# A change to a kernel

A Trainium2 kernel in Tile. Each change is traced through the code before it is run; then its result is given, and at the end why.

## The inputs

From the reference program:

~~~python
kernel_name = 'mk_conv_seq_d2_conv_nchw512_da11cf'
def setup_inputs(seed: int = 0):
    np.random.seed(seed)
    _w = jnp.asarray
    def _rec_inputs():
        import jax
        import jax.numpy as jnp
        _gk = jax.random.key(seed)
        x = -0.0002928 + 1 * jax.random.normal(jax.random.fold_in(_gk, 1), (8, 512, 32, 32), jnp.float32)
        return x
    x = _rec_inputs()
    def _L0_conv_setup():
        import jax, jax.numpy as jnp
        import numpy as np
        import math
        C = 512
        NUM_HEADS = 8
        HEAD_DIM = C // NUM_HEADS
        GROUPS = 8
        EPS = 1e-05
        key = jax.random.key(seed)
        ks = jax.random.split(key, 7)
        B, H, W = (8, 32, 32)
        x = jax.random.normal(ks[0], (B, C, H, W), dtype=jnp.float32)
        gn_scale = jax.random.normal(ks[1], (C,), dtype=jnp.float32) * 0.02 + 1.0
        gn_bias = jax.random.normal(ks[2], (C,), dtype=jnp.float32) * 0.02
        qkv_w = jax.random.normal(ks[3], (3 * C, C), dtype=jnp.float32) / math.sqrt(C)
        qkv_b = jax.random.normal(ks[4], (3 * C,), dtype=jnp.float32) * 0.02
        proj_w = jax.random.normal(ks[5], (C, C), dtype=jnp.float32) / math.sqrt(C)
        proj_b = jax.random.normal(ks[6], (C,), dtype=jnp.float32) * 0.02
        return {'x': x, 'gn_scale': gn_scale, 'gn_bias': gn_bias, 'qkv_w': qkv_w, 'qkv_b': qkv_b, 'proj_w': proj_w, 'proj_b': proj_b}
    _L0_conv_all = _L0_conv_setup()
    _L0_conv_in = {k: v for k, v in _L0_conv_all.items() if k in ('gn_scale', 'gn_bias', 'qkv_w', 'qkv_b', 'proj_w', 'proj_b', )}
    del _L0_conv_all
    def _L1_conv_setup():
        import jax, jax.numpy as jnp
        import numpy as np
        NUM_HEADS = 8
        NUM_GROUPS = 32
        EPS = 1e-05
        key = jax.random.key(seed)
        ks = jax.random.split(key, 7)
        B, C, H, W = (8, 512, 32, 32)
        x = jax.random.normal(ks[0], (B, C, H, W), dtype=jnp.float32)
        gn_w = jnp.ones((C,), dtype=jnp.float32)
        gn_b = jnp.zeros((C,), dtype=jnp.float32)
        qkv_w = jax.random.normal(ks[1], (3 * C, C), dtype=jnp.float32) * (1.0 / np.sqrt(C))
        qkv_b = jnp.zeros((3 * C,), dtype=jnp.float32)
        proj_w = jax.random.normal(ks[2], (C, C), dtype=jnp.float32) * (1.0 / np.sqrt(C))
        proj_b = jnp.zeros((C,), dtype=jnp.float32)
        return {'x': x, 'gn_w': gn_w, 'gn_b': gn_b, 'qkv_w': qkv_w, 'qkv_b': qkv_b, 'proj_w': proj_w, 'proj_b': proj_b}
    _L1_conv_all = _L1_conv_setup()
    _L1_conv_in = {k: v for k, v in _L1_conv_all.items() if k in ('gn_w', 'gn_b', 'qkv_w', 'qkv_b', 'proj_w', 'proj_b', )}
    del _L1_conv_all
    return {
        "x": x,
        "L0_conv_gn_scale": _L0_conv_in["gn_scale"],
        "L0_conv_gn_bias": _L0_conv_in["gn_bias"],
        "L0_conv_qkv_w": _L0_conv_in["qkv_w"],
        "L0_conv_qkv_b": _L0_conv_in["qkv_b"],
        "L0_conv_proj_w": _L0_conv_in["proj_w"],
        "L0_conv_proj_b": _L0_conv_in["proj_b"],
        "L1_conv_gn_w": _L1_conv_in["gn_w"],
        "L1_conv_gn_b": _L1_conv_in["gn_b"],
        "L1_conv_qkv_w": _L1_conv_in["qkv_w"],
        "L1_conv_qkv_b": _L1_conv_in["qkv_b"],
        "L1_conv_proj_w": _L1_conv_in["proj_w"],
        "L1_conv_proj_b": _L1_conv_in["proj_b"],
    }
~~~

## The kernel

This version passes the check below. Parts that the changes do not touch are left out, as marked.

~~~python
import math
from collections import deque
from contextlib import ExitStack
from functools import partial
import concourse.bass as bass
import concourse.tile as tile
from concourse import mybir
from concourse.bass import ts
from concourse.masks import make_identity
F32 = mybir.dt.float32
I32 = mybir.dt.int32
AF = mybir.ActivationFunctionType
ALU = mybir.AluOpType
AX = mybir.AxisListType
DEP = mybir.DependencyInfo(mybir.DependencyClass.Sync, mybir.DependencyReason.DATA)
P = 128
HEADS = 8
EPS = 1e-5
GROUPS = (8, 32)
GAMMA, BETA, QB, KB, VB, PB = range(6)
SUM_MIN, SUM_MAX = 2.0**-20, 2.0**60
def name_of(i):
    return getattr(i, "ins", i).name
def fast_path(ctx, tc, x, qkv_wT, proj_wT, vecs, groups, out, flag):
    nc = tc.nc
    B, C, N = x.shape
    CC = C // P
    D = C // HEADS
    NT = N // P
    FD = 512
    NH = N // FD
    H = P // 2
    FD2 = FD // 2
    BL = 32
    SCALE = 1.0 / math.sqrt(D)
    assert D == H and C == FD
    def pool(name, bufs, **kw):
        return ctx.enter_context(tc.tile_pool(name=name, bufs=bufs, **kw))
    const = pool("const", 1)
    wpool = pool("wpool", 1)
    xnpool = pool("xnpool", 1)
    aopool = pool("aopool", CC)
    vpool = pool("vpool", 1)
    qkpool = pool("qkpool", CC)
    ppool = pool("ppool", 4)
    accpool = pool("accpool", 2)
    tpool = pool("tpool", 1)
    tmppool = pool("tmppool", 2)
    trpool = pool("trpool", 2)
    rbpool = pool("rbpool", 2)
    small = pool("small", 2)
    ps = pool("ps", 1, space=bass.MemoryType.PSUM)
    dram = pool("dram", 2, space=bass.MemoryType.DRAM)
    mids = pool("mids", 1, space=bass.MemoryType.DRAM)
    sbank = [ps.tile([P, 2, FD], F32, tag=f"s{i}", name=f"s{i}") for i in range(2)]
    apair = [ps.tile([P, 2, FD], F32, tag=f"a{i}", name=f"a{i}") for i in range(2)]
    abank = [apair[i // 2][:, i % 2, :] for i in range(4)]
    turns = [t[:, i, :] for i in range(2) for t in (*sbank, *apair)]
    vec = const.tile([P, 2, 6, CC], F32, name="vec")
    gmat = const.tile([P, 2, P], F32, name="gmat")
    ones = const.tile([P, H], F32, name="ones")
    half = const.tile([P, CC], F32, name="half")
    okay = const.tile([P, 2 * BL], F32, name="okay")
    asum = const.tile([P, 2 * B * CC], F32, name="asum")
    mid = [mids.tile([C, N], F32, tag=f"mid{b}", name=f"mid{b}") for b in range(B)]
    units = [(l, b) for l in range(2) for b in range(B)]
    def gate(*insts):
        n = nc.tensor.nop(nofuse=True)
        n = getattr(n, "ins", n)
        for i in insts:
            tc.add_manual_dep(n, name_of(i), DEP, reason="tiles of the PE run independently")
    def load_x(u, tiles):
        l, b = units[u]
        src = x[b] if l == 0 else mid[b]
        for c in range(CC):
            nc.sync.dma_start(tiles[c], src[c * P : (c + 1) * P, :])
    def load_xn(u):
        t = xnpool.tile([P, CC, N], F32, tag="xn", name=f"xn_{u}")
        load_x(u, [t[:, c, :] for c in range(CC)])
        return t
    def load_res(u):
        tiles = [ppool.tile([P, N], F32, tag="p", name=f"x_{u}_{c}") for c in range(CC)]
        load_x(u, tiles)
        return tiles
    def load_weights(l):
        mats = []
        src = qkv_wT[l].rearrange("(c p) o -> p c o", p=P)
        for i in range(3):
            a = wpool.tile([P, CC, C], F32, tag=f"w{i}", name=f"w{i}_{l}")
            nc.sync.dma_start(a, src[:, :, i * C : (i + 1) * C])
            mats.append(a)
        return mats
    def mix_weights(l, mats, engine):
        lefts, parts = [], []
        add, sub = engine.tensor_add, engine.tensor_sub
        for i, a in enumerate(mats):
            a11, a12 = a[:, :2, :FD2], a[:, 2:, :FD2]
            a21, a22 = a[:, :2, FD2:], a[:, 2:, FD2:]
            s1, s2, s4 = (
                wpool.tile([P, 2, FD2], F32, tag=f"s{k}w{i}", name=f"s{k}w{i}_{l}")
                for k in (1, 2, 4)
            )
            parts += [
                partial(add, s1, a21, a22), partial(sub, s2, s1, a11),
                partial(sub, a21, a11, a21), partial(sub, s4, a12, s2),
            ]
            lefts.append({1: a11, 2: a12, 3: s4, 4: a22, 5: s1, 6: s2, 7: a21})
        return lefts, parts
    def mix_x(u, xn):
        b11, b12 = xn[:, :2, :FD], xn[:, :2, FD:]
        b21, b22 = xn[:, 2:, :FD], xn[:, 2:, FD:]
        t1, t2, t4 = (
            tpool.tile([P, 2, FD], F32, tag=f"t{k}", name=f"t{k}_{u}") for k in (1, 2, 4)
        )
        sub = nc.vector.tensor_sub
        parts = (
            lambda: sub(t1, b12, b11), lambda: sub(t2, b22, t1),
            lambda: sub(t4, b21, t2), lambda: sub(b12, b22, b12),
        )
        return {1: b11, 2: b21, 3: b22, 4: t4, 5: t1, 6: t2, 7: b12}, parts
    def load_proj(l):
        w = wpool.tile([P, CC, C], F32, tag="wproj", name=f"wproj_{l}")
        nc.sync.dma_start(w, proj_wT[l].rearrange("(c p) o -> p c o", p=P))
        return w
    def norm_parts(u, xs):
        l, _ = units[u]
        st = {}
        def work(name):
            return small.tile([P, CC], F32, tag=name, name=f"{name}_{u}")
        def stats(c, h):
            if c == 0 and h == 0:
                st["stats"] = small.tile([P, CC, NH, 6], F32, tag="stats", name=f"stats_{u}")
                st["mv"] = small.tile([P, CC, 2], F32, tag="mv", name=f"mv_{u}")
            nc.vector.bn_stats(st["stats"][:, c, h, :], xs[:, c, ts(h, FD)])
        def aggregate():
            for c in range(CC):
                st["last"] = nc.vector.bn_aggr(
                    st["mv"][:, c, :], st["stats"][:, c, :, :].rearrange("p h s -> p (h s)")
                )
        def grouped(bank, rhs, *after):
            gate(*after)
            for r in range(2):
                rows = slice(r * H, (r + 1) * H)
                nc.tensor.matmul(
                    bank[rows, :CC], gmat[rows, l, rows], rhs[rows], start=True, stop=True
                )
        def means(bank, *after):
            grouped(bank, st["mv"][:, :, 0], st["last"], *after)
            mean = st["mean"] = work("mean")
            nc.vector.tensor_copy(mean, bank[:, :CC])
            d = work("d")
            nc.vector.tensor_sub(d, st["mv"][:, :, 0], mean)
            d2 = work("d2")
            nc.vector.tensor_mul(d2, d, d)
            e = st["e"] = work("e")
            st["last"] = nc.vector.tensor_add(e, d2, st["mv"][:, :, 1])
        def variances(bank, *after):
            grouped(bank, st["e"], st["last"], *after)
            var = st["var"] = work("var")
            st["last"] = nc.vector.tensor_scalar_add(var, bank[:, :CC], EPS)
            y = st["y"] = work("y")
            nc.gpsimd.tensor_tensor(y, var, half, ALU.pow)
        def scales():
            y, var = st["y"], st["var"]
            y2 = work("y2")
            nc.vector.tensor_mul(y2, y, y)
            w = work("w")
            nc.vector.tensor_mul(w, y2, var)
            h = work("h")
            nc.vector.tensor_scalar(h, w, -0.5, 1.5, ALU.mult, ALU.add)
            rstd = work("rstd")
            nc.vector.tensor_mul(rstd, y, h)
            st["scale"] = work("scale")
            nc.vector.tensor_mul(st["scale"], rstd, vec[:, l, GAMMA, :])
            ms = work("ms")
            nc.vector.tensor_mul(ms, st["mean"], st["scale"])
            st["shift"] = work("shift")
            nc.vector.tensor_sub(st["shift"], vec[:, l, BETA, :], ms)
        def apply(c, h):
            cols = xs[:, c, ts(h, FD)]
            nc.scalar.activation(
                cols, cols, AF.Identity,
                bias=st["shift"][:, c : c + 1], scale=st["scale"][:, c : c + 1],
            )
        def apply_now(c):
            nc.vector.tensor_scalar(
                xs[:, c, :], xs[:, c, :], st["scale"][:, c : c + 1], st["shift"][:, c : c + 1],
                ALU.mult, ALU.add,
            )
        return st, stats, aggregate, means, variances, scales, apply, apply_now
    def norm_now(u, xs, between):
        _, stats, aggregate, means, variances, scales, apply, apply_now = norm_parts(u, xs)
        for c in range(CC):
            for h in range(NH):
                stats(c, h)
        aggregate()
        means(abank[0])
        variances(abank[2])
        for part in between:
            part()
        scales()
        for c in range(2):
            apply_now(c)
        for c in range(2, CC):
            for h in range(NH):
                apply(c, h)
    class Unit:
        pass
    def blocks(name, left, right, tokens, c11, others, done):
        bx, by, bz = apair[0], sbank[0], sbank[1]
        def products(bank, k, start, stop):
            a, b = left[k], right[k]
            for i in range(4 if tokens else 2):
                if tokens:
                    dst = bank[:, i // 2, (i % 2) * FD2 : (i % 2 + 1) * FD2]
                else:
                    dst = bank[:, i, :]
                for c in range(2):
                    at, moving = (b, a) if tokens else (a, b)
                    nc.tensor.matmul(
                        dst, at[:, c, ts(i, P)], moving[:, c, :],
                        start=start and c == 0 and not (tokens and i % 2),
                        stop=stop and c == 1, skip_group_check=True,
                    )
            done()
        def work(pool, tag, k):
            return pool.tile([P, 2, FD], F32, tag=tag, name=f"{k}_{name}")
        products(bx, 1, True, False)
        p1 = work(accpool, "acc", "p1")
        nc.scalar.copy(p1, bx)
        products(by, 6, True, False)
        u2 = work(trpool, "tr", "u2")
        nc.vector.tensor_add(u2, by, p1)
        products(bx, 2, False, True)
        c11(bx)
        products(by, 7, False, False)
        u3 = work(ppool, "p", "u3")
        nc.vector.tensor_add(u3, by, p1)
        products(bz, 5, True, False)
        others(1, 1, bz, u3)
        products(by, 4, False, True)
        others(1, 0, by, p1)
        products(bz, 3, False, True)
        others(0, 1, bz, u2)
    def projections(w, rest):
        u = w.u
        l, _ = units[u]
        w.last = {"q": [], "k": [], "v": []}
        g = 0
        def done():
            nonlocal g
            g += 1
            for part in rest.get(g, ()):
                part()
        for sel, bias in (("q", QB), ("k", KB)):
            tiles = [
                qkpool.tile([P, N], F32, tag=sel, name=f"{sel}_{u}_{pr}") for pr in range(CC)
            ]
            def c11(bank):
                for i in range(2):
                    w.last[sel].append(
                        nc.scalar.activation(
                            tiles[i][:, :FD], bank[:, i, :], AF.Identity,
                            bias=vec[:, l, bias, i : i + 1],
                        )
                    )
            def others(r, h, bank, more):
                for i in range(2):
                    pr = 2 * r + i
                    w.last[sel].append(
                        nc.vector.scalar_tensor_tensor(
                            tiles[pr][:, ts(h, FD)], bank[:, i, :], vec[:, l, bias, pr : pr + 1],
                            more[:, i, :], ALU.add, ALU.add,
                        )
                    )
            left = w.lefts["qk".index(sel)]
            blocks(f"{sel}_{u}", left, w.right, False, c11, others, done)
            setattr(w, sel, tiles)
        w.v = vpool.tile([P, NT, C], F32, tag="v", name=f"v_{u}")
        def of_tokens(t):
            return t.rearrange("p a (b o) -> p (a b) o", b=2)
        def v11(bank):
            w.last["v"].append(nc.scalar.copy(w.v[:, : NT // 2, :FD2], of_tokens(bank)))
        def v_others(r, h, bank, more):
            w.last["v"].append(
                nc.vector.tensor_add(
                    w.v[:, ts(h, NT // 2), ts(r, FD2)], of_tokens(bank), of_tokens(more)
                )
            )
        blocks(f"v_{u}", w.lefts[2], w.right, True, v11, v_others, done)
    def project(w, after):
        l, b = units[w.u]
        dst = mid[b] if l == 0 else out[b]
        g = 0
        for o in range(CC):
            for h in range(NH):
                bank = turns[2 + g % 2 + 4 * (g // 2 % 2)]
                for c in range(CC):
                    nc.tensor.matmul(
                        bank,
                        w.wproj[:, c, ts(o, P)],
                        w.ao[c][:, ts(h, FD)],
                        start=(c == 0),
                        stop=(c == CC - 1),
                    )
                cols = w.res[o][:, ts(h, FD)]
                w.evac = nc.vector.scalar_tensor_tensor(
                    cols, bank, vec[:, l, PB, o : o + 1], cols, ALU.add, ALU.add
                )
                after(g)
                g += 1
            nc.sync.dma_start(dst[o * P : (o + 1) * P, :], w.res[o])
    def project_last(w, rest):
        l, b = units[w.u]
        dst = mid[b] if l == 0 else out[b]
        def products(g, c):
            o, h = divmod(g, NH)
            nc.tensor.matmul(
                turns[g], w.wproj[:, c, ts(o, P)], w.ao[c][:, ts(h, FD)],
                start=(c == 0), stop=(c == CC - 1),
            )
        for g in range(CC * NH):
            for c in range(CC - 1):
                products(g, c)
        for part in rest:
            part()
        for g in range(CC * NH):
            o, h = divmod(g, NH)
            products(g, CC - 1)
            cols = w.res[o][:, ts(h, FD)]
            nc.vector.scalar_tensor_tensor(
                cols, turns[g], vec[:, l, PB, o : o + 1], cols, ALU.add, ALU.add
            )
            nc.sync.dma_start(dst[o * P : (o + 1) * P, ts(h, FD)], cols)
    def attention(w, at_step):
        u = w.u
        w.ao = [aopool.tile([P, N], F32, tag="ao", name=f"ao_{u}_{pr}") for pr in range(CC)]
        n_chunks = CC * NH
        state = {"exp": {}, "free": [[], []], "acc": {}}
        def scores(s):
            c, t = divmod(s, NT)
            pr, qh = divmod(c, NH)
            bank = sbank[s % 2]
            before = [state["exp"][s - 2]] if s >= 2 else []
            if s == 0:
                before += w.last["q"] + w.last["k"]
            gate(*before)
            for j in range(2):
                for e in range(2):
                    nc.tensor.matmul(
                        bank[e * H : (e + 1) * H, j, :],
                        w.k[pr][j * H : (j + 1) * H, t * P + e * H : t * P + (e + 1) * H],
                        w.q[pr][j * H : (j + 1) * H, ts(qh, FD)],
                        start=True,
                        stop=True,
                    )
            p = ppool.tile([P, 2, FD], F32, tag="p", name=f"p_{u}_{s}")
            state["exp"][s] = nc.scalar.activation(p, bank, AF.Exp, scale=SCALE)
            return p
        def products(s, p):
            c, t = divmod(s, NT)
            pr, qh = divmod(c, NH)
            banks = abank[2 * (c % 2) : 2 * (c % 2) + 2]
            before = [state["exp"][s]]
            if s == 0 and w.evac_before is not None:
                before.append(w.evac_before)
            if t == 0:
                before += state["free"][c % 2]
            if s == 0:
                before += w.last["v"]
            gate(*before)
            for r in range(2):
                rows = slice(r * H, (r + 1) * H)
                for j in range(2):
                    lo = pr * P + j * D
                    nc.tensor.matmul(
                        banks[r][j * H : (j + 1) * H, :],
                        w.v[rows, t, lo : lo + D],
                        p[rows, j, :],
                        start=(t == 0),
                        stop=(t == NT - 1),
                    )
        def summed(s, p):
            c, t = divmod(s, NT)
            if t == 0:
                state["first"] = p
                return
            acc = state["acc"].get(c)
            if t == 1:
                acc = accpool.tile([P, 2, FD], F32, tag="acc", name=f"acc_{u}_{c}")
                state["acc"][c] = acc
                nc.vector.tensor_add(acc, state["first"], p)
            else:
                nc.vector.tensor_add(acc, acc, p)
        def evacuate(c):
            pr, qh = divmod(c, NH)
            banks = abank[2 * (c % 2) : 2 * (c % 2) + 2]
            tmp = tmppool.tile([P, FD], F32, tag="tmp", name=f"tmp_{u}_{c}")
            i0 = nc.scalar.copy(tmp, banks[0])
            i1 = nc.vector.tensor_add(w.ao[pr][:, ts(qh, FD)], banks[1], tmp)
            state["free"][c % 2] = [i0, i1]
        def transposed(c):
            tr = trpool.tile([P, 2, FD], F32, tag="tr", name=f"tr_{u}_{c}")
            nc.vector.transpose(tr, state["acc"].pop(c))
            state["tr"] = tr
        def reduced(c):
            pr, qh = divmod(c, NH)
            if qh == 0:
                state["red"] = small.tile([P, 2, NH, FD // BL], F32, tag="red", name=f"red_{u}_{pr}")
# ... lines 410 to 413 left out
            if qh == NH - 1:
                lt = small.tile([BL, P // BL - 1, 2 * BL], F32, tag="lt", name=f"lt_{u}_{pr}")
                for k in range(1, P // BL):
                    nc.sync.dma_start(
                        lt[:, k - 1, :], red[k * BL : (k + 1) * BL].rearrange("i j h f -> i (j h f)")
                    )
                state["lt"] = lt
        def reciprocals(pr):
            def work(name):
                return small.tile([BL, 2 * BL], F32, tag=name, name=f"{name}_{u}_{pr}")
            lt = state["lt"]
            one, two, tot, rows, rec = map(work, ("one", "two", "tot", "rows", "rec"))
            nc.vector.tensor_add(
                one, state["red"][:BL].rearrange("i j h f -> i (j h f)"), lt[:, 0, :]
            )
            nc.vector.tensor_add(two, lt[:, 1, :], lt[:, 2, :])
            nc.vector.tensor_add(tot, one, two)
            nc.vector.transpose(rows, tot)
            nc.vector.reciprocal(rec, rows)
            ok = okay[:BL]
            nc.vector.scalar_tensor_tensor(ok, tot, SUM_MAX, ok, ALU.is_le, ALU.mult)
            nc.vector.scalar_tensor_tensor(ok, tot, SUM_MIN, ok, ALU.is_ge, ALU.mult)
            drec = dram.tile([2, N], F32, tag="drec", name=f"drec_{u}_{pr}")
            nc.sync.dma_start(
                drec.rearrange("j (p i) -> p j i", i=BL), rec.rearrange("p (j i) -> p j i", i=BL)
            )
            rb = rbpool.tile([P, N], F32, tag="rb", name=f"rb_{u}_{pr}")
            for j in range(2):
                nc.sync.dma_start(
                    rb[j * H : (j + 1) * H, :], drec[j : j + 1, :].to_broadcast([H, N])
                )
            state["rb"] = rb
        def divide(pr):
            col = u * CC + pr
            nc.vector.scalar_tensor_tensor(
                w.ao[pr], w.ao[pr], 1.0, state["rb"], ALU.mult, ALU.mult,
                accum_out=asum[:, col : col + 1],
            )
        def add_bias(pr, h):
            cols = w.ao[pr][:, ts(h, FD)]
            nc.scalar.activation(
                cols, cols, AF.Identity, bias=vec[:, units[u][0], VB, pr : pr + 1]
            )
        prev = None
        for s in range(n_chunks * NT):
            c, t = divmod(s, NT)
            p = scores(s)
            if prev is not None:
                products(s - 1, prev)
            if t == 0 and c > 0:
                evacuate(c - 1)
                transposed(c - 1)
            if t == 2 and c > 0:
                reduced(c - 1)
            if c % NH == 1 and t == 0 and c > 1:
                reciprocals(c // NH - 1)
            if c % NH == 1 and t == 6 and c > 1:
                divide(c // NH - 1)
            if c % NH == 1 and t == 7 and 1 < c < n_chunks - 1:
                add_bias(c // NH - 1, 0)
            if c % NH == 0 and t == 1 and c > 2:
                add_bias(c // NH - 2, 1)
            summed(s, p)
            at_step(s, state)
            prev = p
        products(n_chunks * NT - 1, prev)
        evacuate(n_chunks - 1)
        for h in range(NH):
            add_bias(CC - 2, h)
        transposed(n_chunks - 1)
        reduced(n_chunks - 1)
        def divide_last():
            divide(CC - 1)
            for h in range(NH):
                add_bias(CC - 1, h)
        return lambda: reciprocals(CC - 1), divide_last
    xn = load_xn(0)
    nc.sync.dma_start(vec, vecs.rearrange("p (l v c) -> p l v c", l=2, v=6))
    nc.sync.dma_start(gmat, groups.rearrange("l p m -> p l m"))
    mats = load_weights(0)
    wproj = load_proj(0)
    nc.vector.memset(ones, 1.0)
    nc.vector.memset(half, -0.5)
    nc.vector.memset(okay, 1.0)
    lefts, mixing_w = mix_weights(0, mats, nc.vector)
    norm_now(0, xn, mixing_w[:2])
    right, mixing = mix_x(0, xn)
    for part in mixing[:2]:
        part()
    old = None
    rest = ()
    for u in range(2 * B):
        w = Unit()
        w.u, w.right, w.lefts = u, right, lefts
        w.evac_before = None
        for part in mixing[2:]:
            part()
        if u == 0:
            rest = {g: mixing_w[2 * i + 2 : 2 * i + 4] for i, g in enumerate((1, 3, 5, 8, 10))}
        else:
            rest = {g: [part] for g, part in zip((4, 10), rest)}
        projections(w, rest)
        if old is not None:
            old.wproj = wproj
            old.res = load_res(old.u)
        nxt = None
        if u + 1 < 2 * B:
            xn = load_xn(u + 1)
            nxt = norm_parts(u + 1, xn)
            right, mixing = mix_x(u + 1, xn)
        if u == B - 1:
            lefts, mixing_w = mix_weights(1, load_weights(1), nc.gpsimd)
            for part in mixing_w:
                part()
        def stats_of(i):
            if nxt is not None and 0 <= i < CC * NH:
                nxt[1](i // NH, i % NH)
        if old is not None:
            project(old, lambda g: stats_of(g - 2))
            w.evac_before = old.evac
            for i in range(CC * NH - 2, CC * NH):
                stats_of(i)
            if old.u == B - 1:
                wproj = load_proj(1)
        late = 1 if u == 0 else 0
        def at_step(s, state):
            if nxt is None:
                return
            st, stats, aggregate, means, variances, scales, apply, _ = nxt
            c, t = divmod(s, NT)
            c -= late
            pair = 1 - late
            free = state["free"][pair]
            if u == 0 and NT // 2 <= s < NT:
                for i in range(2):
                    stats_of(2 * (s - NT // 2) + i)
            if c == 0 and t == 1:
                aggregate()
            elif c == 0 and t == 3:
                means(abank[2 * pair], *(free or [w.evac_before]))
                free[:] = [st["last"]]
            elif c == 0 and t == 6:
                variances(abank[2 * pair], *free)
                free[:] = [st["last"]]
            elif c == 1 and t == 3:
                scales()
            elif 2 <= c < 2 + CC and t in (2, 5):
                apply(c - 2, int(t == 5))
            elif c == 2 + CC and t in (2, 5):
                mixing[int(t == 5)]()
        rest = attention(w, at_step)
        old = w
    old.res = load_res(old.u)
    old.wproj = wproj
    project_last(old, rest)
    fin = small.tile([P, 2 * B * CC], F32, tag="fin", name="fin", bufs=1)
    nc.vector.tensor_scalar(fin, asum, 0.0, 0.0, ALU.mult, ALU.is_equal)
    low = small.tile([P, 2], F32, tag="low", name="low", bufs=1)
    nc.vector.tensor_reduce(low[:, 0:1], fin, AX.X, ALU.min)
    nc.vector.tensor_reduce(low[:, 1:2], okay, AX.X, ALU.min)
    both = small.tile([P, 1], F32, tag="both", name="both", bufs=1)
    nc.vector.tensor_mul(both, low[:, 0:1], low[:, 1:2])
    nc.tensor.matmul(abank[0][:1, :1], both, ones[:, :1], start=True, stop=True)
    nc.vector.tensor_copy(flag, abank[0][:1, :1])
def general_path(ctx, tc, x, qkv_wT, proj_wT, vecs, groups, out):
    nc = tc.nc
    B, C, N = x.shape
    CC = C // P
    D = C // HEADS
    NT = N // P
    FD = 512
    NH = N // FD
    QC = 256
    KT = FD // P
    SCALE = 1.0 / math.sqrt(D)
    def pool(name, bufs, **kw):
        return ctx.enter_context(tc.tile_pool(name="g" + name, bufs=bufs, **kw))
# ... lines 591 to 593 left out
    aopool = pool("aopool", CC)
    vpool = pool("vpool", NT)
    qkpool = pool("qkpool", 1)
    ppool = pool("ppool", 2)
    ptpool = pool("ptpool", 2)
    small = pool("small", 2)
    ps_s = pool("ps_s", 2, space=bass.MemoryType.PSUM)
    ps_1 = pool("ps_1", 4, space=bass.MemoryType.PSUM)
    def bank(name):
        return ps_1.tile([P, FD], F32, tag="bank", name="g" + name)
    vec = const.tile([P, 2, 6, CC], F32, name="gvec")
    nc.sync.dma_start(vec, vecs.rearrange("p (l v c) -> p l v c", l=2, v=6))
    gmat = const.tile([P, 2, P], F32, name="ggmat")
    nc.sync.dma_start(gmat, groups.rearrange("l p m -> p l m"))
    wqkv, wproj = [], []
    for l in range(2):
        w = const.tile([P, CC, 3 * C], F32, name=f"gwqkv_{l}")
        nc.sync.dma_start(w, qkv_wT[l].rearrange("(c p) o -> p c o", p=P))
        wqkv.append(w)
        w = const.tile([P, CC, C], F32, name=f"gwproj_{l}")
        nc.sync.dma_start(w, proj_wT[l].rearrange("(c p) o -> p c o", p=P))
        wproj.append(w)
    ident = const.tile([P, P], F32, name="gident")
    make_identity(nc, ident)
    def group_norm(l, xs):
        def work(name, *shape):
            return small.tile([P, *(shape or (CC,))], F32, tag=name, name=f"g{name}_{l}")
# ... lines 621 to 652 left out
        scale = work("scale")
# ... lines 654 to 658 left out
        xn = []
        for c in range(CC):
            t = xnpool.tile([P, N], F32, tag="xn", name=f"gxn_{l}_{c}")
# ... lines 662 to 666 left out
    def layer(l, b, xs):
        xn = group_norm(l, xs)
        vT = []
        for t in range(NT):
# ... lines 671 to 676 left out
            v = vpool.tile([P, C], F32, tag="v", name=f"gv_{l}_{t}")
# ... lines 678 to 680 left out
        for pr in range(CC):
            q = qkpool.tile([P, N], F32, tag="q", name=f"gq_{l}_{pr}")
            k = qkpool.tile([P, N], F32, tag="k", name=f"gk_{l}_{pr}")
            ao = aopool.tile([P, N], F32, tag="ao", name=f"gao_{l}_{pr}")
# ... lines 685 to 703 left out
            for chunk in range(N // QC):
                pav = bank(f"pav_{l}_{pr}_{chunk}")
                for j in range(2):
                    rows = slice(j * D, (j + 1) * D)
                    pts = ptpool.tile([P, NT, QC], F32, tag="pts", name=f"gpts_{l}_{pr}_{chunk}_{j}")
                    for col in range(QC // P):
                        i = chunk * (QC // P) + col
                        name = f"{l}_{pr}_{i}_{j}"
                        s = ps_s.tile([P, N], F32, tag="s", name=f"gs_{name}")
# ... lines 713 to 717 left out
                        nmax = small.tile([P, 1], F32, tag="nmax", name=f"gnmax_{name}")
                        nc.vector.tensor_reduce(nmax, s, AX.X, ALU.max, negate=True)
                        p = ppool.tile([P, N], F32, tag="p", name=f"gp_{name}")
                        sums = small.tile([P, 1], F32, tag="sums", name=f"gsums_{name}")
                        nc.scalar.activation(p, s, AF.Exp, bias=nmax, accum_out=sums)
                        rsum = small.tile([P, 1], F32, tag="rsum", name=f"grsum_{name}")
# ... lines 724 to 754 left out
    with tc.For_i(0, B, 1) as b:
        xs = []
        for c in range(CC):
            t = xpool.tile([P, N], F32, tag="x", name=f"gx_{c}")
# ... lines 759 to 766 left out
def attention_blocks_kernel(tc, x, qkv_wT, proj_wT, vecs, groups, out):
    nc = tc.nc
    with tc.tile_pool(name="flag", bufs=1) as keep:
        flag = keep.tile([1, 1], I32, name="flag")
        with ExitStack() as ctx:
            ctx.enter_context(tc.manual_schedule())
            fast_path(ctx, tc, x, qkv_wT, proj_wT, vecs, groups, out, flag)
        good = nc.values_load(flag[0:1, 0:1], min_val=0, max_val=P)
        with tc.If(good < P):
            with ExitStack() as ctx:
                general_path(ctx, tc, x, qkv_wT, proj_wT, vecs, groups, out)
def kernel(**inputs):
# ... lines 779 to 782 left out
    B, C, H, W = given["x"].shape
# ... lines 784 to 806 left out
    aps = {
        name: nc.dram_tensor(name, a.shape, mybir.dt.from_np(a.dtype), kind="ExternalInput").ap()
        for name, a in arrays.items()
    }
    out = nc.dram_tensor("out_dram", (B, C, H * W), F32, kind="ExternalOutput").ap()
# ... lines 812 to 824 left out
~~~

## The check

Each version is built for the chip and then run in the instruction-level simulator with its race detector on. The run must end, and the outputs must be finite and agree with the reference within bounds. A version can fail by a data race, a semaphore race, a deadlock, NaN or inf, wrong values, a read of memory that it has not written, or a refusal by the build. The simulator fills memory that was never written with NaN and refuses most reads of bytes that still belong to an earlier tile. Tile gives a tile its slot at its first write; tiles of one tag take their slots in the order in which the code first writes them, while other ready work may be reordered; a deadlock over slots is found when the kernel is built. The race detector takes semaphore waits and drains, with what follows from them, as order. Queue order serves between TensorE's matmuls and transposes, except in the row-tile case below; on another engine it does not order a compute instruction's write after an earlier compute instruction's read, whatever the distance. It also counts as data races, when nothing orders them, two engines on one PSUM bank and 32-partition quadrant, reads included; two matmuls from different row tiles of one tiling mode into one bank and quadrant; and two Pool instructions in which different Q7 cores both read or both write the same 16 partitions, the cores being counted from each operand's start partition. A wait on an engine's compute instruction covers its earlier compute instructions. Most reads of SBUF or PSUM bytes last written under another tensor's name are refused, padding included.

## Change 1, to the kernel above

~~~diff
--- before.py
+++ after.py
@@ -39,7 +39,7 @@
     const = pool("const", 1)
     wpool = pool("wpool", 1)
     xnpool = pool("xnpool", 1)
-    aopool = pool("aopool", CC)
+    aopool = pool("aopool", 1)
     vpool = pool("vpool", 1)
     qkpool = pool("qkpool", CC)
     ppool = pool("ppool", 4)
@@ -47,7 +47,7 @@
     tpool = pool("tpool", 1)
     tmppool = pool("tmppool", 2)
     trpool = pool("trpool", 2)
-    rbpool = pool("rbpool", 2)
+    rbpool = pool("rbpool", 1)
     small = pool("small", 2)
     ps = pool("ps", 1, space=bass.MemoryType.PSUM)
     dram = pool("dram", 2, space=bass.MemoryType.DRAM)
@@ -90,10 +90,10 @@
             nc.sync.dma_start(a, src[:, :, i * C : (i + 1) * C])
             mats.append(a)
         return mats
-    def mix_weights(l, mats, engine):
+    def mix_weights(l, mats, engine, first=0):
         lefts, parts = [], []
         add, sub = engine.tensor_add, engine.tensor_sub
-        for i, a in enumerate(mats):
+        for i, a in enumerate(mats, first):
             a11, a12 = a[:, :2, :FD2], a[:, 2:, :FD2]
             a21, a22 = a[:, :2, FD2:], a[:, 2:, FD2:]
             s1, s2, s4 = (
@@ -106,20 +106,21 @@
             ]
             lefts.append({1: a11, 2: a12, 3: s4, 4: a22, 5: s1, 6: s2, 7: a21})
         return lefts, parts
-    def mix_x(u, xn):
-        b11, b12 = xn[:, :2, :FD], xn[:, :2, FD:]
-        b21, b22 = xn[:, 2:, :FD], xn[:, 2:, FD:]
+    def mix_right(name, low, high):
+        b11, b12 = low[:, :, :FD], low[:, :, FD:]
+        b21, b22 = high[:, :, :FD], high[:, :, FD:]
         t1, t2, t4 = (
-            tpool.tile([P, 2, FD], F32, tag=f"t{k}", name=f"t{k}_{u}") for k in (1, 2, 4)
+            tpool.tile([P, 2, FD], F32, tag=f"{name[0]}{k}", name=f"{name}_t{k}")
+            for k in (1, 2, 4)
         )
         sub = nc.vector.tensor_sub
         parts = (
-            lambda: sub(t1, b12, b11), lambda: sub(t2, b22, t1),
-            lambda: sub(t4, b21, t2), lambda: sub(b12, b22, b12),
+            partial(sub, t1, b12, b11), partial(sub, t2, b22, t1),
+            partial(sub, t4, b21, t2), partial(sub, b12, b22, b12),
         )
         return {1: b11, 2: b21, 3: b22, 4: t4, 5: t1, 6: t2, 7: b12}, parts
-    def load_proj(l):
-        w = wpool.tile([P, CC, C], F32, tag="wproj", name=f"wproj_{l}")
+    def load_proj(l, tag):
+        w = wpool.tile([P, CC, C], F32, tag=tag, name=f"wproj_{l}_{tag}")
         nc.sync.dma_start(w, proj_wT[l].rearrange("(c p) o -> p c o", p=P))
         return w
     def norm_parts(u, xs):
@@ -206,8 +207,9 @@
                 apply(c, h)
     class Unit:
         pass
-    def blocks(name, left, right, tokens, c11, others, done):
-        bx, by, bz = apair[0], sbank[0], sbank[1]
+    def blocks(name, left, right, tokens, c11, others, done, u3_in):
+        bx, by, bz = apair[0], sbank[0], apair[1]
+        sums = []
         def products(bank, k, start, stop):
             a, b = left[k], right[k]
             for i in range(4 if tokens else 2):
@@ -222,32 +224,39 @@
                         start=start and c == 0 and not (tokens and i % 2),
                         stop=stop and c == 1, skip_group_check=True,
                     )
-            done()
         def work(pool, tag, k):
-            return pool.tile([P, 2, FD], F32, tag=tag, name=f"{k}_{name}")
+            sums.append(pool.tile([P, 2, FD], F32, tag=tag, name=f"{k}_{name}"))
+            return sums[-1]
         products(bx, 1, True, False)
         p1 = work(accpool, "acc", "p1")
         nc.scalar.copy(p1, bx)
+        done(sums)
         products(by, 6, True, False)
         u2 = work(trpool, "tr", "u2")
         nc.vector.tensor_add(u2, by, p1)
+        done(sums)
         products(bx, 2, False, True)
         c11(bx)
+        done(sums)
         products(by, 7, False, False)
-        u3 = work(ppool, "p", "u3")
+        u3 = work(*u3_in, "u3")
         nc.vector.tensor_add(u3, by, p1)
+        done(sums)
         products(bz, 5, True, False)
         others(1, 1, bz, u3)
+        done(sums)
         products(by, 4, False, True)
         others(1, 0, by, p1)
+        done(sums)
         products(bz, 3, False, True)
         others(0, 1, bz, u2)
+        done(sums)
     def projections(w, rest):
         u = w.u
         l, _ = units[u]
         w.last = {"q": [], "k": [], "v": []}
         g = 0
-        def done():
+        def done(_):
             nonlocal g
             g += 1
             for part in rest.get(g, ()):
@@ -274,7 +283,7 @@
                         )
                     )
             left = w.lefts["qk".index(sel)]
-            blocks(f"{sel}_{u}", left, w.right, False, c11, others, done)
+            blocks(f"{sel}_{u}", left, w.right, False, c11, others, done, (ppool, "p"))
             setattr(w, sel, tiles)
         w.v = vpool.tile([P, NT, C], F32, tag="v", name=f"v_{u}")
         def of_tokens(t):
@@ -287,36 +296,52 @@
                     w.v[:, ts(h, NT // 2), ts(r, FD2)], of_tokens(bank), of_tokens(more)
                 )
             )
-        blocks(f"v_{u}", w.lefts[2], w.right, True, v11, v_others, done)
+        blocks(f"v_{u}", w.lefts[2], w.right, True, v11, v_others, done, (ppool, "p"))
     def project(w, after):
         l, b = units[w.u]
         dst = mid[b] if l == 0 else out[b]
         g = 0
-        for o in range(CC):
-            for h in range(NH):
-                bank = turns[2 + g % 2 + 4 * (g // 2 % 2)]
-                for c in range(CC):
-                    nc.tensor.matmul(
-                        bank,
-                        w.wproj[:, c, ts(o, P)],
-                        w.ao[c][:, ts(h, FD)],
-                        start=(c == 0),
-                        stop=(c == CC - 1),
-                    )
-                cols = w.res[o][:, ts(h, FD)]
-                w.evac = nc.vector.scalar_tensor_tensor(
-                    cols, bank, vec[:, l, PB, o : o + 1], cols, ALU.add, ALU.add
+        def plus(to, o, cols, more):
+            return nc.vector.scalar_tensor_tensor(
+                to, cols, vec[:, l, PB, o : o + 1], more, ALU.add, ALU.add
+            )
+        def done(sums):
+            nonlocal g
+            g += 1
+            for i in range(2):
+                if g == 2:
+                    u2 = sums[1][:, i, :]
+                    plus(u2, i, w.res[i][:, FD:], u2)
+                elif g == 4:
+                    u3 = sums[2][:, i, :]
+                    plus(u3, 2 + i, w.res[2 + i][:, FD:], u3)
+                elif g == 5:
+                    p1 = sums[0][:, i, :]
+                    plus(p1, 2 + i, w.res[2 + i][:, :FD], p1)
+            after(g)
+        def store(o, h):
+            nc.sync.dma_start(dst[o * P : (o + 1) * P, ts(h, FD)], w.res[o][:, ts(h, FD)])
+        def c11(bank):
+            for i in range(2):
+                cols = w.res[i][:, :FD]
+                plus(cols, i, bank[:, i, :], cols)
+                store(i, 0)
+        def others(r, h, bank, more):
+            for i in range(2):
+                o = 2 * r + i
+                w.evac[h] = nc.vector.tensor_add(
+                    w.res[o][:, ts(h, FD)], bank[:, i, :], more[:, i, :]
                 )
-                after(g)
-                g += 1
-            nc.sync.dma_start(dst[o * P : (o + 1) * P, :], w.res[o])
+                store(o, h)
+        w.evac = [None, None]
+        blocks(f"o_{w.u}", w.left, w.right_o, False, c11, others, done, (rbpool, "rb"))
     def project_last(w, rest):
         l, b = units[w.u]
         dst = mid[b] if l == 0 else out[b]
         def products(g, c):
             o, h = divmod(g, NH)
             nc.tensor.matmul(
-                turns[g], w.wproj[:, c, ts(o, P)], w.ao[c][:, ts(h, FD)],
+                turns[g], w.wproj[:, c, ts(o, P)], w.ao[c // 2][:, c % 2, ts(h, FD)],
                 start=(c == 0), stop=(c == CC - 1),
             )
         for g in range(CC * NH):
@@ -334,16 +359,28 @@
             nc.sync.dma_start(dst[o * P : (o + 1) * P, ts(h, FD)], cols)
     def attention(w, at_step):
         u = w.u
-        w.ao = [aopool.tile([P, N], F32, tag="ao", name=f"ao_{u}_{pr}") for pr in range(CC)]
+        w.ao = [
+            aopool.tile([P, 2, N], F32, tag=f"ao{i}", name=f"ao_{u}_{i}") for i in range(2)
+        ]
         n_chunks = CC * NH
-        state = {"exp": {}, "free": [[], []], "acc": {}}
+        n_steps = n_chunks * NT
+        state = {"exp": [], "p": [], "free": [[], []], "acc": {}}
         def scores(s):
             c, t = divmod(s, NT)
             pr, qh = divmod(c, NH)
-            bank = sbank[s % 2]
-            before = [state["exp"][s - 2]] if s >= 2 else []
+            if s < 6:
+                bank = (*sbank, apair[1])[s % 3]
+                before = state["exp"][s - 3 : s - 2] if s >= 3 else []
+            elif s == n_steps - 1:
+                bank = apair[0]
+                before = state["free"][0]
+            else:
+                bank = sbank[s % 2]
+                before = [state["exp"][s - (3 if s < 8 else 2)]]
             if s == 0:
-                before += w.last["q"] + w.last["k"]
+                before = before + w.last["q"] + w.last["k"] + w.evac_before[:1]
+            elif s == 2:
+                before = before + w.evac_before
             gate(*before)
             for j in range(2):
                 for e in range(2):
@@ -355,19 +392,20 @@
                         stop=True,
                     )
             p = ppool.tile([P, 2, FD], F32, tag="p", name=f"p_{u}_{s}")
-            state["exp"][s] = nc.scalar.activation(p, bank, AF.Exp, scale=SCALE)
+            exp = nc.scalar.activation(p, bank, AF.Exp, scale=SCALE)
+            state["exp"].append(exp)
+            state["p"].append(p)
             return p
-        def products(s, p):
+        def products(s):
+            p = state["p"][s]
             c, t = divmod(s, NT)
             pr, qh = divmod(c, NH)
             banks = abank[2 * (c % 2) : 2 * (c % 2) + 2]
             before = [state["exp"][s]]
-            if s == 0 and w.evac_before is not None:
-                before.append(w.evac_before)
             if t == 0:
                 before += state["free"][c % 2]
             if s == 0:
-                before += w.last["v"]
+                before += w.last["v"] + w.evac_before
             gate(*before)
             for r in range(2):
                 rows = slice(r * H, (r + 1) * H)
@@ -397,7 +435,7 @@
             banks = abank[2 * (c % 2) : 2 * (c % 2) + 2]
             tmp = tmppool.tile([P, FD], F32, tag="tmp", name=f"tmp_{u}_{c}")
             i0 = nc.scalar.copy(tmp, banks[0])
-            i1 = nc.vector.tensor_add(w.ao[pr][:, ts(qh, FD)], banks[1], tmp)
+            i1 = nc.vector.tensor_add(w.ao[pr // 2][:, pr % 2, ts(qh, FD)], banks[1], tmp)
             state["free"][c % 2] = [i0, i1]
         def transposed(c):
             tr = trpool.tile([P, 2, FD], F32, tag="tr", name=f"tr_{u}_{c}")
@@ -420,7 +458,7 @@
                 state["lt"] = lt
         def reciprocals(pr):
             def work(name):
-                return small.tile([BL, 2 * BL], F32, tag=name, name=f"{name}_{u}_{pr}")
+                return small.tile([BL, 2 * BL], F32, tag=name, name=f"{name}_{u}_{pr}", bufs=1)
             lt = state["lt"]
             one, two, tot, rows, rec = map(work, ("one", "two", "tot", "rows", "rec"))
             nc.vector.tensor_add(
@@ -446,20 +484,24 @@
         def divide(pr):
             col = u * CC + pr
             nc.vector.scalar_tensor_tensor(
-                w.ao[pr], w.ao[pr], 1.0, state["rb"], ALU.mult, ALU.mult,
+                w.ao[pr // 2][:, pr % 2, :], w.ao[pr // 2][:, pr % 2, :], 1.0, state["rb"], ALU.mult, ALU.mult,
                 accum_out=asum[:, col : col + 1],
             )
         def add_bias(pr, h):
-            cols = w.ao[pr][:, ts(h, FD)]
+            cols = w.ao[pr // 2][:, pr % 2, ts(h, FD)]
             nc.scalar.activation(
                 cols, cols, AF.Identity, bias=vec[:, units[u][0], VB, pr : pr + 1]
             )
-        prev = None
-        for s in range(n_chunks * NT):
+        follow = {s: [s - 1] for s in range(NT, n_steps)}
+        follow.update({s: [s - 2] for s in range(2, NT - 1)})
+        follow[NT - 1] = [NT - 3, NT - 2]
+        follow[n_steps - 2] = []
+        follow[n_steps - 1] = [n_steps - 3, n_steps - 2]
+        for s in range(n_steps):
             c, t = divmod(s, NT)
             p = scores(s)
-            if prev is not None:
-                products(s - 1, prev)
+            for done in follow.get(s, ()):
+                products(done)
             if t == 0 and c > 0:
                 evacuate(c - 1)
                 transposed(c - 1)
@@ -469,14 +511,11 @@
                 reciprocals(c // NH - 1)
             if c % NH == 1 and t == 6 and c > 1:
                 divide(c // NH - 1)
-            if c % NH == 1 and t == 7 and 1 < c < n_chunks - 1:
-                add_bias(c // NH - 1, 0)
-            if c % NH == 0 and t == 1 and c > 2:
-                add_bias(c // NH - 2, 1)
+            if c % NH == 0 and t in (2, 3) and c > 2:
+                add_bias(c // NH - 2, t - 2)
             summed(s, p)
             at_step(s, state)
-            prev = p
-        products(n_chunks * NT - 1, prev)
+        products(n_steps - 1)
         evacuate(n_chunks - 1)
         for h in range(NH):
             add_bias(CC - 2, h)
@@ -486,86 +525,83 @@
             divide(CC - 1)
             for h in range(NH):
                 add_bias(CC - 1, h)
-        return lambda: reciprocals(CC - 1), divide_last
+        w.right_o, mixing = mix_right(f"o_{u}", *w.ao)
+        return {4: [lambda: reciprocals(CC - 1)], 10: [divide_last], 12: mixing[:2], 14: mixing[2:]}
     xn = load_xn(0)
     nc.sync.dma_start(vec, vecs.rearrange("p (l v c) -> p l v c", l=2, v=6))
     nc.sync.dma_start(gmat, groups.rearrange("l p m -> p l m"))
-    mats = load_weights(0)
-    wproj = load_proj(0)
+    lefts, mixing_w = mix_weights(0, load_weights(0), nc.vector)
+    (left_o,), mixing_o = mix_weights(0, [load_proj(0, "wproj")], nc.vector, 3)
     nc.vector.memset(ones, 1.0)
     nc.vector.memset(half, -0.5)
     nc.vector.memset(okay, 1.0)
-    lefts, mixing_w = mix_weights(0, mats, nc.vector)
     norm_now(0, xn, mixing_w[:2])
-    right, mixing = mix_x(0, xn)
+    right, mixing = mix_right("x_0", xn[:, :2], xn[:, 2:])
     for part in mixing[:2]:
         part()
+    rest = {g: mixing_w[2 * i + 2 : 2 * i + 4] for i, g in enumerate((1, 3, 5, 8, 10))}
+    rest[12] = mixing_o
     old = None
-    rest = ()
     for u in range(2 * B):
         w = Unit()
         w.u, w.right, w.lefts = u, right, lefts
-        w.evac_before = None
+        w.evac_before = []
         for part in mixing[2:]:
             part()
-        if u == 0:
-            rest = {g: mixing_w[2 * i + 2 : 2 * i + 4] for i, g in enumerate((1, 3, 5, 8, 10))}
-        else:
-            rest = {g: [part] for g, part in zip((4, 10), rest)}
+        if u == B + 1:
+            rest[16] = mixing_o
         projections(w, rest)
         if old is not None:
-            old.wproj = wproj
             old.res = load_res(old.u)
         nxt = None
         if u + 1 < 2 * B:
             xn = load_xn(u + 1)
             nxt = norm_parts(u + 1, xn)
-            right, mixing = mix_x(u + 1, xn)
+            right, mixing = mix_right(f"x_{u + 1}", xn[:, :2], xn[:, 2:])
         if u == B - 1:
             lefts, mixing_w = mix_weights(1, load_weights(1), nc.gpsimd)
             for part in mixing_w:
                 part()
-        def stats_of(i):
-            if nxt is not None and 0 <= i < CC * NH:
+        def stats_of(*which):
+            for i in which if nxt is not None else ():
                 nxt[1](i // NH, i % NH)
         if old is not None:
-            project(old, lambda g: stats_of(g - 2))
+            old.left = left_o
+            stats_after = {3: (0, 1, 2), 4: (3,), 6: (4, 5), 7: (6, 7)}
+            project(old, lambda g: stats_of(*stats_after.get(g, ())))
             w.evac_before = old.evac
-            for i in range(CC * NH - 2, CC * NH):
-                stats_of(i)
             if old.u == B - 1:
-                wproj = load_proj(1)
+                (left_o,), mixing_o = mix_weights(1, [load_proj(1, "wproj")], nc.vector, 3)
         late = 1 if u == 0 else 0
         def at_step(s, state):
             if nxt is None:
                 return
             st, stats, aggregate, means, variances, scales, apply, _ = nxt
             c, t = divmod(s, NT)
+            pair = (c + 1) % 2
+            free = state["free"][pair]
             c -= late
-            pair = 1 - late
-            free = state["free"][pair]
             if u == 0 and NT // 2 <= s < NT:
-                for i in range(2):
-                    stats_of(2 * (s - NT // 2) + i)
-            if c == 0 and t == 1:
+                stats_of(2 * s - NT, 2 * s - NT + 1)
+            if c == 1 and t == 1:
                 aggregate()
-            elif c == 0 and t == 3:
-                means(abank[2 * pair], *(free or [w.evac_before]))
+            elif c == 1 and t == 3:
+                means(abank[2 * pair], *free)
                 free[:] = [st["last"]]
-            elif c == 0 and t == 6:
+            elif c == 1 and t == 5:
                 variances(abank[2 * pair], *free)
                 free[:] = [st["last"]]
-            elif c == 1 and t == 3:
+            elif c == 2 and t == 0:
                 scales()
-            elif 2 <= c < 2 + CC and t in (2, 5):
-                apply(c - 2, int(t == 5))
+            elif 2 <= c < 2 + CC and t in (4, 6):
+                apply(c - 2, int(t == 6))
             elif c == 2 + CC and t in (2, 5):
                 mixing[int(t == 5)]()
         rest = attention(w, at_step)
         old = w
     old.res = load_res(old.u)
-    old.wproj = wproj
-    project_last(old, rest)
+    old.wproj = load_proj(1, "w0")
+    project_last(old, [part for g in (4, 10) for part in rest[g]])
     fin = small.tile([P, 2 * B * CC], F32, tag="fin", name="fin", bufs=1)
     nc.vector.tensor_scalar(fin, asum, 0.0, 0.0, ALU.mult, ALU.is_equal)
     low = small.tile([P, 2], F32, tag="low", name="low", bufs=1)
~~~

### Trace

1. Hunks in order.
 - `aopool` 4→1, `rbpool` 2→1.
 - `mix_weights` gains `first`, giving tags `s1w3`, `s2w3`, `s4w3`.
 - `mix_x` becomes `mix_right`, with tags `x1/x2/x4` and `o1/o2/o4`.
 - `load_proj` takes a tag.
 - `blocks`: `bz` moves from `sbank[1]` to `apair[1]`, `done(sums)` runs after each evacuation, and `u3` gets a selectable pool.
 - `project` becomes a seven-product block with half-row stores.
 - `attention`: two paired `ao` tiles, three score banks for s<6, `apair[0]` at s=63, and a new `follow` table.
 - `reciprocals`: five tags at `bufs=1`.
 - `add_bias` moves; `rest` is now a dict.
 - The main loop has new mixing times, statistics times and norm banks; the last unit reloads the projection into `w0`.

2. Space, bytes per partition.
 - `wpool`: 4×8192 + 12×2048 = 57344.
 - `xn`, `ao` (2×8192), `v`, `p`: 4×16384 = 65536.
 - `qk` 32768, `acc` 8192, `t` 6×4096 = 24576, `tmp` 4096, `tr` 8192, `rb` 4096.
 - const: 192+1024+256+32+256+256 = 2016.
 - small: stats 384, mv 64, thirteen names 832, red 512, lt 1536, five names 1280, fin/low/both 320, together 4928.
 - flag 32.

 The sum is 211776 against about 208 KiB (about 212,800), so about 1,000 are left. With the five small tags still doubled it would be 213056, too much; `bufs=1` is what makes it fit. `reduced` is partly left out, so a tile there is not counted. It fits on the printed lines.

3. Single `rb` slot: can `u3` of `project` meet a live `rb`? `reciprocals(CC-1)` fills it at g=4 of the next `projections`, and `divide_last` reads it at g=10. `project` follows and writes `u3`, last read by `others(1, 1, bz, u3)`. The next `rb` comes at c=3 of the attention. Inside attention each `rb` is written at t=0 and divided at t=6 of the same chunk, two chunks before the next. In each case the last read comes before the next tile's first write in the code, so no cycle forms.

4. Weight mixing times. At u=0, `mixing_w` parts 2..11 run at g=1,3,5,8,10. Product 7 of q needs part 2, run at g=1; the v parts are done by g=10, before v starts at g=14. `mixing_o` runs at g=12, well before the first `project` in u=1. Layer 1's projection is loaded in u=8 after `project(7)`, where `old.left = left_o` was already set to the layer-0 views; `rest[16] = mixing_o` at u=9 precedes `project(8)`. Every view is mixed once.

5. `ao` mixing. `rest` gives g=4 reciprocals, g=10 division and bias, g=12 `mixing[:2]`, g=14 the others. `add_bias` now runs at c=4 (pair 0, divided at c=3) and c=6 (pair 1, divided at c=5); pair 2 follows at the end and pair 3 in `divide_last`. All halves get their bias before g=12. The new `ao` is first written by `evacuate(0)` of the next attention, after `project(old)` in every queue, so the single slot is free.

6. Algebra of `project`. `sums` is [p1, u2, u3].
 - g=2 adds bias and residual of rows 0,1, second half, to u2, whose only later use is `others(0, 1, bz, u2)`.
 - g=4 treats u3 for rows 2,3, second half, before `others(1, 1, ...)`.
 - g=5 treats p1 for rows 2,3, first half, before `others(1, 0, by, p1)`; u3 has already taken the plain p1.
 - `c11` covers rows 0,1, first half.

 Each quarter gets bias and residual once. The operands start at partition 0, with at most one PSUM input. `mix_right` splits contraction as pairs 0,1 and 2,3, matching `a[:, :2]` and `a[:, 2:]`.

7. Score banks. s=0,3 use `sbank[0]`, s=1,4 `sbank[1]`, s=2,5 `apair[1]`; gates for 3,4,5 are exp 0,1,2. s=6 waits exp 3 (`sbank[0]`), s=7 exp 4 (`sbank[1]`), s=8 exp 6. Chunk 1 first writes `apair[1]` in `products(8)`, gated on exp 8; a ScalarE wait covers exp 5. At s=63 `apair[0]` was last used by chunk 6, evacuated at s=56; `before = state["free"][0]` holds both evacuations, and chunk 7 lives in `apair[1]`.

8. Entry into attention after `project`. The final `evac` values are `others(1,0)` on `sbank[0]` and `others(0,1)` on `apair[1]`. s=0 gates on the first, s=2 on both, `products(0)` on both plus v. ScalarE's p1 read of `apair[0]` is covered because VectorE's u2 consumed p1 first.

9. At u=0 `evac_before` is empty: is s=2 on `apair[1]` ordered after `v_others(0, 1, bz, u2)`? The gate names nothing, and only Tile's automatic wait on the overlapping tile remains, put on the first matmul, while the second row tile has none named. The earlier code exposed the same read with the same footprint: `bz` was `sbank[1]`, and s=1 wrote it behind an empty gate. s=0 on `sbank[0]` is also unchanged. The access moves from s=1 to s=2 without losing a wait. How Tile orders the second row tile here is not printed, so some doubt stays.

10. `follow`: s=2..6 emit products 0..4, s=7 emits 5 and 6, s=8 emits 7, up to s=61 emitting 60; 62 emits none, 63 emits 61 and 62, then 63. All occur once, in order. With four `p` slots, p_6 needs p_2, whose products were emitted at s=4; p_63 needs p_59, emitted at s=60. PE never queues behind an exp whose slot depends on a later product.

11. Norm banks. For u≥1 true c=1 gives pair 0, just evacuated; gates use `free[0]`, replaced by the last reader, and `products(16)` takes it up. For u=0 true c=2 gives pair 1 after `evacuate(1)`. Variances are issued at t=5, scales at the next chunk's t=0. Applies at t=4,6 end at c=5; `mixing[0]`, `mixing[1]` come at c=6, true c=7 for u=0. Statistics: 0–2, 3, 4–5, 6–7, all eight before `aggregate`.

12. Last unit. `load_proj(1, "w0")` writes a new name over a slot whose reads ended in `projections(15)`. `project_last` takes only rest 4 and 10, so `ao` and the weights are unmixed, and pairs 0..2 are biased before use. The `o_15` tiles are never written and so take no slot.

13. Slots of `p` in `project`: four residual tiles fill the pool, and `u3` goes to `rb` instead, so no fifth tile is wanted. Attention's first exps wait for the half-row stores, which need only earlier work.

14. The forecast is a pass. The riskiest new access is the score write to `apair[1]` at s=2, closed for u≥1 by `before = before + w.evac_before`; u=0 rests on the automatic wait. The margin of about 1,000 bytes is the other risk.

Verdict before the run: it passes the check (chance of passing: 79 in 100).

### Result

The version passed the check.

## Why change 1 passed

A near version deadlocked:

~~~text
DeadlockException: Deadlock detected!
Tile u3_o_0_1650 (needed by I-1651, InstTensorTensor from kernel.py::243) is waiting for a slot of tag 'p' of pool 'ppool' (bufs=4); all of that tag's slots are held by x_0_0_1603, x_0_1_1604, x_0_2_1605, x_0_3_1606.
If the tiles on a line above must be live at the same time, raise bufs= for their tag or give some of them another tag.
  line 848, in kernel: with tile.TileContext(nc) as tc:
~~~

From that version to this one:

~~~diff
--- before.py
+++ after.py
@@ -208,5 +208,5 @@
     class Unit:
         pass
-    def blocks(name, left, right, tokens, c11, others, done):
+    def blocks(name, left, right, tokens, c11, others, done, u3_in):
         bx, by, bz = apair[0], sbank[0], apair[1]
         sums = []
@@ -240,5 +240,5 @@
         done(sums)
         products(by, 7, False, False)
-        u3 = work(ppool, "p", "u3")
+        u3 = work(*u3_in, "u3")
         nc.vector.tensor_add(u3, by, p1)
         done(sums)
@@ -284,5 +284,5 @@
                     )
             left = w.lefts["qk".index(sel)]
-            blocks(f"{sel}_{u}", left, w.right, False, c11, others, done)
+            blocks(f"{sel}_{u}", left, w.right, False, c11, others, done, (ppool, "p"))
             setattr(w, sel, tiles)
         w.v = vpool.tile([P, NT, C], F32, tag="v", name=f"v_{u}")
@@ -297,5 +297,5 @@
                 )
             )
-        blocks(f"v_{u}", w.lefts[2], w.right, True, v11, v_others, done)
+        blocks(f"v_{u}", w.lefts[2], w.right, True, v11, v_others, done, (ppool, "p"))
     def project(w, after):
         l, b = units[w.u]
@@ -335,5 +335,5 @@
                 store(o, h)
         w.evac = [None, None]
-        blocks(f"o_{w.u}", w.left, w.right_o, False, c11, others, done)
+        blocks(f"o_{w.u}", w.left, w.right_o, False, c11, others, done, (rbpool, "rb"))
     def project_last(w, rest):
         l, b = units[w.u]
~~~

The place likeliest to break is `u3` of the output block. Before `project(old, ...)`, `old.res = load_res(old.u)` writes four tiles with `tag="p"`, and `ppool` has four slots. All four residuals stay live past the write of `u3`. `others(1, 1, bz, u3)` reads `u3` and writes the second halves of rows 2 and 3, and only afterwards do `others(1, 0, by, p1)` and `others(0, 1, bz, u2)` finish the rest and store it.

The near version took `u3` by `work(ppool, "p", "u3")`. Its message names `u3_o_0_1650` as waiting for tag 'p', with `x_0_0_1603` to `x_0_3_1606` holding all four slots. The cycle follows from the code: rows 2 and 3 need `u3`, rows 0 and 1 are finished by `others(0, 1, bz, u2)`, whose `products(bz, 3, False, True)` must follow the read of `bz` by `others(1, 1, bz, u3)`, `u3` needs a slot, and a slot needs a finished residual.

This version passes `(rbpool, "rb")` for that block, so `u3 = work(*u3_in, "u3")` asks for the one `rb` slot. That slot is free: `divide_last`, run at g=10 of `projections`, is the last reader of the earlier `rb`, and the next `rb` is written by `reciprocals` in the following attention, after `others(1, 1, bz, u3)`.

The deciding rule comes from the code and the message: a tag's live tiles must not outnumber its `bufs`.

The trace in hindsight. Step 13 decided it ("so no fifth tile is wanted"), with step 3 showing that the borrowed `rb` slot is free in time; step 14 named another access and the space margin as the risks, though the near run failed at this one. The space total recounts to 211776 of about 212,800, leaving about 1,000. Step 2 rested partly on the left-out lines of `reduced`; the build settles that the version fits. Step 9 left open how the second row tile at u=0 is ordered after the read of `apair[1]`; the run settles it for the checker, not for the chip.

To carry over. When a block reused for a new stage takes scratch from a tag whose slots that stage's inputs already fill, count the live tiles at the scratch's first write. If scratch moves to another tag, check that the tag's last reader comes before and its next writer after.
